# A change to a kernel

A Trainium2 kernel in raw Bass. Each change is traced through the code before it is run; then its result is given, and at the end why.

## The inputs

From the reference program:

~~~python
kernel_name = 'mk_adj_resnorm_d4_adj_r2_033fe9'
~~~

The reference program's inputs, by name, type and shape:

~~~text
x: float32 [4096, 128]
adj: float32 [4096, 4096]
L0_gnn_v_node_feats: float32 [4096, 128]
L0_gnn_uv_W1: float32 [128, 128]
L0_gnn_uv_b1: float32 [128]
L0_gnn_uv_W2: float32 [128, 128]
L0_gnn_uv_b2: float32 [128]
L0_gnn_uv_W3: float32 [128, 128]
L0_gnn_uv_b3: float32 [128]
L0_gnn_vu_W1: float32 [128, 128]
L0_gnn_vu_b1: float32 [128]
L0_gnn_vu_W2: float32 [128, 128]
L0_gnn_vu_b2: float32 [128]
L0_gnn_vu_W3: float32 [128, 128]
L0_gnn_vu_b3: float32 [128]
L1_gnn_W: float32 [128, 128]
L1_gnn_b: float32 [128]
L2_gnn_W: float32 [128, 128]
L2_gnn_b: float32 [128]
~~~

## The kernel

This version passes the check below. Parts that the changes do not touch are left out, as marked.

~~~python
from contextlib import ExitStack
from collections import namedtuple
import concourse.bass as bass
from concourse import mybir
NODES, FEATURES = 4096, 128
P = 128
BLOCK = 512
BLOCKS = NODES // BLOCK
HALF = BLOCKS // 2
TILES = BLOCK // P
NODE_TILES = NODES // P
GRANULE_TILES = 2
GRANULE = GRANULE_TILES * BLOCK
GRANULES_PER_BLOCK = TILES // GRANULE_TILES
RAW_SLOTS = 4
SPLIT_SLOTS = 4
LEAD = 3
ADJ_T = NODES // (TILES * BLOCK)
ADJ = ADJ_T + BLOCKS * BLOCKS
LN_EPS = 1e-5
LEAK = 0.01
# ... lines 22 to 38 stand in the diff
    Group(5, 1, 3, -1, (0, 1, 2, 3), (7, 6, 5, 4), (), False),
    Group(6, 0, 0, +1, (3, 2, 1, 0), (), (), True),
    Group(6, 1, 4, +1, (0, 1, 2, 3, 4, 5, 6, 7), (), (), False),
    Group(7, 0, 7, -1, (0, 1, 2, 3, 4, 5, 6, 7), (), (), False),
    Group(7, 1, 3, -1, (0, 1, 2, 3, 4, 5, 6, 7), (), (), False),
]
def blocks_of(group):
    return group.own + group.shared
def granules_of(group):
# ... lines 48 to 103 stand in the diff
    ds = bass.ds
    ctx = ExitStack()
    with ctx:
        def sb(name, shape, dt=f32):
            return ctx.enter_context(nc.sbuf_tensor(name, shape, dt))
        def bank_pair(name):
            return ctx.enter_context(nc.psum_tensor(name, [P, 2 * BLOCK], f32))
        def bank(name):
            return ctx.enter_context(nc.psum_tensor(name, [P, BLOCK], f32))
        def sem(name):
            return ctx.enter_context(nc.semaphore(name))
        raw = sb("raw", [P, RAW_SLOTS, TILES * BLOCK])
        mat_hi = sb("mat_hi", [P, SPLIT_SLOTS, GRANULE], f32r)
        mat_lo = sb("mat_lo", [P, SPLIT_SLOTS, GRANULE], f32r)
        u_hi = [sb(f"u_hi{k}", [P, NODES], f32r) for k in range(2)]
        u_lo = [sb(f"u_lo{k}", [P, NODES], f32r) for k in range(2)]
# ... lines 120 to 131 stand in the diff
        moments = sb("moments", [P, TILES, 2])
        wait_carrier = sb("wait_carrier", [P, 1])
        var_eps = sb("var_eps", [P, TILES])
        root = sb("root", [P, TILES])
        inv_root = sb("inv_root", [P, TILES])
        newton = sb("newton", [P, TILES])
        better_root = sb("better_root", [P, TILES])
        rstd = sb("rstd", [P, TILES])
        scale_out = sb("scale_out", [P, TILES])
        scale_in = sb("scale_in", [P, TILES])
# ... lines 142 to 150 left out
        conv1_scale = sb("conv1_scale", [P, NODE_TILES])
        conv2_scale = sb("conv2_scale", [P, NODE_TILES])
        col_sum = sb("col_sum", [P, NODE_TILES])
        col_zero = sb("col_zero", [P, NODE_TILES])
        col_safe = sb("col_safe", [P, NODE_TILES])
        col_inv = sb("col_inv", [P, NODE_TILES])
        col_not = sb("col_not", [P, NODE_TILES])
# ... lines 158 to 164 stand in the diff
        acc = bank_pair("acc")
        part = bank_pair("part")
        dense = [bank("dense0"), bank("dense1")]
        natural = bank("natural")
        projected = bank("projected")
        raw_loaded = [sem(f"raw_loaded{k}") for k in range(RAW_SLOTS)]
        x_loaded = [sem(f"x_loaded{k}") for k in range(BLOCKS)]
        constants_loaded = sem("constants_loaded")
        ones_set = sem("ones_set")
        hi_done = sem("hi_done")
        lo_done = sem("lo_done")
        granule_used = sem("granule_used")
        row_added = sem("row_added")
        evacuated = sem("evacuated")
        part_free = sem("part_free")
        dense_done = [sem(f"dense_done{k}") for k in range(3)]
        pre_ready = [sem(f"pre_ready{k}") for k in range(3)]
        act_ready = [sem(f"act_ready{k}") for k in range(3)]
# ... lines 183 to 189 stand in the diff
        normed = sem("normed")
        turned_done = sem("turned_done")
        turned_ready = sem("turned_ready")
        project_done = sem("project_done")
        saved = sem("saved")
        vector_step = sem("vector_step")
        degree_step = sem("degree_step")
        x_hi_ready = sem("x_hi_ready")
        x_split = sem("x_split")
        degree_summed = sem("degree_summed")
        degree_safe_ready = sem("degree_safe_ready")
        degree_root_ready = sem("degree_root_ready")
        degrees_ready = sem("degrees_ready")
        out_stored = sem("out_stored")
        def cols(block):
            return ds(block * BLOCK, BLOCK)
        def tile(t):
            return slice(t * P, (t + 1) * P)
        def bank_of(pair, n):
            return pair[:, ds((n & 1) * BLOCK, BLOCK)]
        def part_turn(turn):
            return before(turn.group, lambda g: 1 if g.shared else 0) + turn.i
        def partial_cols(turn):
            low = HALF if max(turn.group.first_out, turn.group.first_out + turn.group.step) >= HALF else 0
# ... lines 214 to 225 stand in the diff
                        sp.wait_ge(lo_done, GRANULES_PER_BLOCK * (number - RAW_SLOTS + 1))
                    sp.dma_start(raw[:, slot, :],
                                 stream[ds(turn.out * BLOCKS + (first + jb), 1), :, :].rearrange("o p n -> (o p) n"))\
                      .then_inc(raw_loaded[slot], 16)
            run_turns(sp, turn_loads)
        @block.gpsimd
        def _(pool):
            nc.gpsimd.memset(ones[:], 1.0).then_inc(ones_set, 1)
            pool.wait_ge(ones_set, 1)
            nc.gpsimd.memset(row_sums[:], 0.0).then_inc(row_added, 1)
            nc.gpsimd.memset(normed_n[:, 0:1], 0.0).then_inc(saved, 1)
            for sweep in range(KINDS.index(MLP_LAST), len(KINDS)):
                group = GROUPS[2 * sweep]
# ... lines 239 to 245 stand in the diff
                        pool.dma_start(out[ds(out_block, 1), :, :].rearrange("o p n -> (o p) n"),
                                       normed_n[:]).then_inc(out_stored, 16)
                        pool.wait_ge(out_stored, 16 * (i + 1))
                        nc.gpsimd.tensor_tensor(pool_scratch[:], ones[:], ones[:], ALU.add).then_inc(saved, 1)
# ... lines 250 to 265 stand in the diff
                slot = block_place % RAW_SLOTS
                if k % GRANULES_PER_BLOCK == 0:
                    act.wait_ge(raw_loaded[slot], 16 * (turn_block_round(turn) + block_place // RAW_SLOTS + 1))
                if not (isinstance(number, int) and number < SPLIT_SLOTS):
                    act.wait_ge(granule_used, number - SPLIT_SLOTS + 1)
                start = (k % GRANULES_PER_BLOCK) * GRANULE
                if not is_counted(turn, k):
                    nc.scalar.activation(mat_hi[:, k % SPLIT_SLOTS, :], raw[:, slot, start:start + GRANULE],
                                         ACT.Copy).then_inc(hi_done, 1)
                    return
                for t in range(GRANULE_TILES):
                    jt = blocks_of(turn.group)[block_place] * TILES + (k % GRANULES_PER_BLOCK) * GRANULE_TILES + t
                    done = nc.scalar.activation(
                        mat_hi[:, k % SPLIT_SLOTS, t * BLOCK:(t + 1) * BLOCK],
                        raw[:, slot, start + t * BLOCK:start + (t + 1) * BLOCK], ACT.Copy,
                        accum_out=col_sums[:, jt, ds(turn.out, 1)])
                done.then_inc(hi_done, 1)
# ... lines 283 to 313 stand in the diff
                elif step == "turned":
# ... lines 315 to 344 stand in the diff
                                         ACT.Copy).then_inc(part_free, 1)
# ... lines 346 to 352 stand in the diff
                                            x_res[:, c * BLOCK:(c + 1) * BLOCK], ACT.Copy)
                done.then_inc(x_hi_ready, 1)
            split_x(0)
            for k in range(LEAD):
                granule(first, k)
# ... lines 358 to 368 stand in the diff
            def granule(turn, k):
                number = turn.granule0 + k
                slot = (k // GRANULES_PER_BLOCK) % RAW_SLOTS
                start = (k % GRANULES_PER_BLOCK) * GRANULE
                dve.wait_ge(hi_done, number + 1)
                if is_counted(turn, k):
                    g = turn.group
                    adds_before = (before(g, lambda q: len(q.counted) * TILES)
                                   + turn.i * len(g.counted) * TILES
                                   + sorted(g.counted).index(k // GRANULES_PER_BLOCK) * TILES
                                   + (k % GRANULES_PER_BLOCK) * GRANULE_TILES)
                    for t in range(GRANULE_TILES):
                        dve.wait_ge(row_added, adds_before + t + 1)
                        nc.vector.tensor_tensor(row_sums[:, cols(turn.out)], row_sums[:, cols(turn.out)],
                                                raw[:, slot, start + t * BLOCK:start + (t + 1) * BLOCK],
                                                ALU.add).then_inc(row_added, 1)
# ... lines 385 to 400 stand in the diff
                    nc.vector.scalar_tensor_tensor(act_t[:], pre_t[:], LEAK, pre_t[:], ALU.mult,
                                                   ALU.max).then_inc(act_ready[k], 1)
                elif step == "moments":
                    dve.wait_ge(natural_done, e + 1)
                    x_here = x_res[:, cols(where)]
                    if kind != MLP_LAST:
                        dve.wait_ge(saved, norm_tail + 1)
# ... lines 408 to 440 stand in the diff
                        signalled(nc.vector.bn_aggr(moments[:, c, :], stats[:, c, :]))
                    wait_own()
                    nc.vector.tensor_scalar(var_eps[:], moments[:, :, 1], LN_EPS, None,
                                            ALU.add).then_inc(var_ready, 1)
                elif step == "norm":
                    dve.wait_ge(root_ready, norm_tail + 1)
                    signalled(nc.vector.reciprocal(inv_root[:], root[:]))
                    wait_own()
                    signalled(nc.vector.scalar_tensor_tensor(newton[:], var_eps[:], 0.5, inv_root[:],
                                                             ALU.mult, ALU.mult))
                    wait_own()
                    signalled(nc.vector.scalar_tensor_tensor(better_root[:], root[:], 0.5, newton[:],
# ... lines 453 to 464 stand in the diff
                    assert count[0] == VECTOR_STEPS[kind], (kind, count[0])
# ... lines 466 to 482 stand in the diff
                    steps[0] += 1
                    instruction.then_inc(degree_step, 1)
                    dve.wait_ge(degree_step, steps[0])
                dve.wait_ge(degree_summed, 1)
                chained(nc.vector.tensor_scalar(degree[:], projected[:, 0:NODE_TILES], 1.0, None, ALU.add))
                chained(nc.vector.tensor_scalar(is_zero[:], degree[:], 0.0, None, ALU.is_equal))
                nc.vector.tensor_tensor(degree_safe[:], degree[:], is_zero[:], ALU.add)\
# ... lines 490 to 499 left out
                chained(nc.vector.scalar_tensor_tensor(degree_work[:], degree_safe[:], 0.5, degree_inv[:],
                                                       ALU.mult, ALU.mult))
                chained(nc.vector.scalar_tensor_tensor(degree_better[:], degree_root[:], 0.5, degree_work[:],
                                                       ALU.mult, ALU.add))
                chained(nc.vector.tensor_tensor(root_or_zero[:], degree_better[:], not_zero[:], ALU.mult))
                chained(nc.vector.reciprocal(conv2_scale[:], root_or_zero[:]))
                chained(nc.vector.reciprocal(degree_inv[:], degree_better[:]))
# ... lines 507 to 529 stand in the diff
                nc.vector.tensor_tensor(u_lo[0][:, here], x_res[:, here], u_hi[0][:, here].bitcast(f32),
                                        ALU.subtract).then_inc(x_split, 1)
                if c == BLOCKS - 1:
                    dve.wait_ge(x_split, BLOCKS)
                    nc.vector.memset(inv_root[:], 0.0).then_inc(u_ready, 1)
            split_x(0)
            for k in range(LEAD):
                granule(first, k)
                split_x(k + 1)
            for c in range(LEAD + 1, BLOCKS):
# ... lines 540 to 572 stand in the diff
                    done.then_inc(natural_done, 1)
                elif step == "turn_x":
                    pe.wait_ge(normed, norm_tail + 1)
                    for c in range(TILES):
                        done = nc.tensor.transpose(dense[1][:, tile(c)], normed_n[:, tile(c)], ident[:])
                    done.then_inc(turned_done, 1)
                elif step == "project":
# ... lines 580 to 585 stand in the diff
                    done.then_inc(project_done, 1)
            def sum_degrees():
                counted = sum(HALF * TILES * len(g.counted) for g in GROUPS)
                assert counted == BLOCKS * NODE_TILES
                pe.wait_ge(row_added, counted + 1)
                pe.wait_ge(ones_set, 1)
                for t in range(NODE_TILES):
                    done = nc.tensor.matmul(projected[:, t:t + 1], row_sums[:, tile(t)], ones[:],
                                            start=True, stop=True)
# ... lines 595 to 601 stand in the diff
                    if turn.fresh:
                        pe.wait_ge(u_ready, n)
                if group.shared:
                    pe.wait_ge(part_free, part_turn(turn) + 1)
                acc_out, part_out = bank_of(acc, n), bank_of(part, n)
                last_own, last_shared = len(group.own) - 1, len(blocks_of(group)) - 1
                for k in range(turn.granules):
                    place = k // GRANULES_PER_BLOCK
                    jb, shared = blocks_of(group)[place], place > last_own
                    if k % GRANULES_PER_BLOCK == 0:
                        if isinstance(n, int) and n == 0:
                            pe.wait_ge(x_split, place + 1)
                        elif (turn.fresh and place == last_own) or (group.shared and place == last_shared):
                            pe.wait_ge(u_ready, n + 1)
                    pe.wait_ge(lo_done, turn.granule0 + k + 1)
                    for target, parity in ((acc_out, here), (part_out, there))[:1 + shared]:
                        first_place = len(group.own) if target is part_out else 0
                        for t in range(GRANULE_TILES):
                            jt = jb * TILES + (k % GRANULES_PER_BLOCK) * GRANULE_TILES + t
                            start = place == first_place and k % GRANULES_PER_BLOCK == 0 and t == 0
                            stop = k == turn.granules - 1 and t == GRANULE_TILES - 1
                            strip = slice(t * BLOCK, (t + 1) * BLOCK)
                            hi, lo = mat_hi[:, k % SPLIT_SLOTS, strip], mat_lo[:, k % SPLIT_SLOTS, strip]
                            nc.tensor.matmul(target, u_hi[parity][:, tile(jt)], hi, start=start, stop=False)
                            nc.tensor.matmul(target, u_hi[parity][:, tile(jt)], lo, start=False, stop=False)
# ... lines 627 to 640 stand in the diff
    import numpy as np
    import concourse.bacc as bacc
    from concourse.bass_utils import run_bass_kernel_spmd
    a, x = np.asarray(adj), np.asarray(x)
    strip = (-1, P, TILES * BLOCK)
    arrays = {
        "stream": np.concatenate([
            x.reshape(ADJ_T, -1, P, FEATURES).transpose(0, 2, 1, 3).reshape(strip),
# ... lines 649 to 666 left out
~~~

## The check

Each version is built for the chip and then run in the instruction-level simulator with its race detector on. The run must end, and the outputs must be finite and agree with the reference within bounds. A version can fail by a data race, a semaphore race, a deadlock, NaN or inf, wrong values, a read of memory that it has not written, or a refusal by the build. The simulator fills memory that was never written with NaN and refuses most reads of bytes that still belong to an earlier tile. The race detector takes semaphore waits and drains, with what follows from them, as order. Queue order serves between TensorE's matmuls and transposes, except in the row-tile case below; on another engine it does not order a compute instruction's write after an earlier compute instruction's read, whatever the distance. It also counts as data races, when nothing orders them, two engines on one PSUM bank and 32-partition quadrant, reads included; two matmuls from different row tiles of one tiling mode into one bank and quadrant; and two Pool instructions in which different Q7 cores both read or both write the same 16 partitions, the cores being counted from each operand's start partition. A wait on an engine's compute instruction covers its earlier compute instructions. Most reads of SBUF or PSUM bytes last written under another tensor's name are refused, padding included.

## Change 1, to the kernel above

~~~diff
--- before.py
+++ after.py
@@ -22,17 +22,18 @@
 MLP_U, MLP_LAST, CONV_1, CONV_2, HYPER = range(5)
 KINDS = [MLP_U, MLP_U, MLP_U, MLP_U, MLP_LAST, CONV_1, CONV_2, HYPER]
 FIRST_NORMED = BLOCKS * KINDS.index(MLP_LAST)
+FIRST_SCALED = BLOCKS * KINDS.index(CONV_1)
 DEGREE_TURN = FIRST_NORMED
 Group = namedtuple("Group", "sweep second first_out step own shared counted adds_partial")
 GROUPS = [
     Group(0, 0, 0, +1, (0, 1, 2, 3, 4, 5, 6, 7), (), (), False),
-    Group(0, 1, 4, +1, (4, 5, 6, 7), (0, 1, 2, 3), (6, 7), False),
+    Group(0, 1, 4, +1, (4, 5, 6, 7), (0, 1, 2, 3), (2, 3, 6, 7), False),
     Group(1, 0, 7, -1, (4, 5, 6, 7), (), (), True),
-    Group(1, 1, 3, -1, (0, 1, 2, 3), (7, 6, 5, 4), (4, 5, 6, 7), False),
-    Group(2, 0, 0, +1, (3, 2, 1, 0), (), (2, 3), True),
+    Group(1, 1, 3, -1, (0, 1, 2, 3), (7, 6, 5, 4), (2, 3, 4, 5), False),
+    Group(2, 0, 0, +1, (3, 2, 1, 0), (), (), True),
     Group(2, 1, 4, +1, (6, 7, 4, 5), (0, 1, 2, 3), (2, 3, 4, 5), False),
-    Group(3, 0, 7, -1, (4, 5, 6, 7), (), (2, 3), True),
-    Group(3, 1, 3, -1, (0, 1, 2, 3), (7, 6, 5, 4), (2, 3), False),
+    Group(3, 0, 7, -1, (4, 5, 6, 7), (), (), True),
+    Group(3, 1, 3, -1, (2, 3, 0, 1), (7, 6, 5, 4), (2, 3, 6, 7), False),
     Group(4, 0, 0, +1, (3, 2, 1, 0), (), (), True),
     Group(4, 1, 4, +1, (4, 5, 6, 7), (0, 1, 2, 3), (), False),
     Group(5, 0, 7, -1, (4, 5, 6, 7), (), (), True),
@@ -48,56 +49,89 @@
     return GRANULES_PER_BLOCK * len(blocks_of(group))
 def before(group, count):
     return sum(HALF * count(g) for g in GROUPS[:GROUPS.index(group)])
-Turn = namedtuple("Turn", "group i n out tail tail_out kind fresh last granules granule0 block0")
-def turn_of(group, i, fresh=False, last=False):
-    n = BLOCKS * group.sweep + HALF * group.second + i
+Turn = namedtuple("Turn", "group i n out tails fresh last granules granule0 block0")
+Tail = namedtuple("Tail", "kind n out sweep stage")
+ALL, FIRST, SECOND = range(3)
+LONG_TAILS = (MLP_LAST, CONV_1)
+def turn_of(group, i, last=False):
+    sweep, per_turn = group.sweep, granules_of(group)
+    fresh = isinstance(i, int) and i == 0 and not group.second
+    first_of_group = isinstance(i, int) and i == 0
+    n = BLOCKS * sweep + HALF * group.second + i
     out = group.first_out + group.step * i
-    kind = None if fresh and group.sweep == 0 else KINDS[group.sweep - 1 if fresh else group.sweep]
-    return Turn(group, i, n, out, n - 1, out if fresh else out - group.step, kind, fresh, last,
-                granules_of(group), before(group, granules_of) + i * granules_of(group),
+    tails = []
+    if fresh:
+        if sweep:
+            tails.append(Tail(KINDS[sweep - 1], n - 1, out, sweep - 1, ALL))
+    else:
+        kind = KINDS[sweep]
+        split = kind in LONG_TAILS
+        second_turn = isinstance(i, int) and i == 1 and not group.second
+        if split and not second_turn and (not group.second or first_of_group):
+            tails.append(Tail(kind, n - 2, out - 2 * group.step, sweep, SECOND))
+        tails.append(Tail(kind, n - 1, out - group.step, sweep, FIRST if split and not group.second else ALL))
+    return Turn(group, i, n, out, tails, fresh, last, per_turn,
+                before(group, granules_of) + i * per_turn,
                 before(group, lambda g: len(blocks_of(g))) + i * len(blocks_of(group)))
 def run_turns(eng, body):
     for group in GROUPS:
+        split = KINDS[group.sweep] in LONG_TAILS
         at_end = group is GROUPS[-1]
-        if not group.second:
-            body(turn_of(group, 0, fresh=True))
-        with eng.Fori(0 if group.second else 1, HALF - 1 if at_end else HALF) as i:
+        start = (int(split) if group.second else 1 + split)
+        for i in range(start):
+            body(turn_of(group, i))
+        with eng.Fori(start, HALF - 1 if at_end else HALF) as i:
             body(turn_of(group, i))
         if at_end:
             body(turn_of(group, HALF - 1, last=True))
-def tensor_places(turn):
-    if turn.kind == MLP_U:
+def tensor_places(turn, tail):
+    if tail.kind == MLP_U:
         return {"dense1": 0, "dense2": 2, "dense3": 4, "natural": 5 if turn.fresh else 6}
-    if turn.kind == MLP_LAST:
+    if tail.kind == MLP_LAST:
         start = {"dense1": 0, "dense2": 2, "dense3": 4}
+        if tail.stage == SECOND:
+            return {"turn_x": 5, "project": 6}
+        if tail.stage == FIRST:
+            return start | {"natural": 7}
         if turn.fresh:
             return start | {"natural": 5, "turn_x": 5, "project": 5}
-        if turn.granules == 8:
-            return start | {"natural": 6, "turn_x": 7, "project": 7}
-        return start | {"natural": 6, "turn_x": 10, "project": 11}
-    if turn.kind == CONV_1:
-        return {"natural": 0} | ({"turn_x": 4, "project": 5} if turn.fresh else {"turn_x": 5, "project": 6})
+        return start | {"natural": 7, "turn_x": 10, "project": 11}
+    if tail.kind == CONV_1:
+        if tail.stage == SECOND:
+            return {"turn_x": 0, "project": 2}
+        if tail.stage == FIRST:
+            return {"natural": 1}
+        return {"natural": 1} | ({"turn_x": 4, "project": 5} if turn.fresh else {"turn_x": 9, "project": 11})
     return {"natural": 0}
-def split_places(turn):
-    end = turn.granules + LEAD
-    if turn.kind == MLP_U:
+def split_places(turn, tail):
+    if tail.kind == MLP_U:
         return {"leaky1": 5, "leaky2": 7, "leaky3": 9, "operand": 10 if turn.fresh else 11}
-    if turn.kind == MLP_LAST:
-        start = {"scales": 3, "leaky1": 5, "leaky2": 7, "leaky3": 9}
-        if turn.granules == 8:
-            at = 10 if turn.fresh else end
-            return start | {"moments": at, "root": at, "norm": at, "turned": at, "operand": at}
-        return start | {"moments": 11, "root": 11, "norm": 12, "turned": 13, "operand": 14}
-    if turn.kind == CONV_1:
-        start = {"scales": 3, "moments": 4, "norm": 5, "root": 6}
-        return start | ({"turned": 9, "operand": 10} if turn.fresh else {"turned": 10, "operand": 11})
-    if turn.kind == CONV_2:
-        return {"scales": 3, "moments": 4, "norm": 5, "root": 6, "operand": 8}
-    return {"scales": 3, "moments": 4, "norm": 5, "root": 6}
-VECTOR_STEPS = {MLP_U: 0, MLP_LAST: 12, CONV_1: 18, CONV_2: 18, HYPER: 15}
-def vector_steps_before(kind, tail):
-    first = BLOCKS * KINDS.index(kind)
-    return sum(BLOCKS * VECTOR_STEPS[k] for k in KINDS[:KINDS.index(kind)]) + (tail - first) * VECTOR_STEPS[kind]
+    if tail.kind == MLP_LAST:
+        start = {"leaky1": 4, "leaky2": 7, "leaky3": 9}
+        if tail.stage == SECOND:
+            return {"scale_in": 4, "moments": 4, "root": 6, "norm": 6, "turned": 10, "operand": 11}
+        if tail.stage == FIRST:
+            return start
+        if turn.fresh:
+            return start | {"scale_in": 4, "moments": 10, "root": 10, "norm": 10, "turned": 10, "operand": 10}
+        return start | {"scale_in": 12, "moments": 12, "root": 12, "norm": 12, "turned": 14, "operand": 15}
+    if tail.kind == CONV_1:
+        if tail.stage == SECOND:
+            return {"scale_in": 3, "turned": 4, "operand": 6}
+        if tail.stage == FIRST:
+            return {"scale_out": 3, "moments": 5, "root": 7, "norm": 8}
+        if turn.fresh:
+            return {"scale_out": 3, "scale_in": 3, "moments": 4, "root": 6, "norm": 5, "turned": 9, "operand": 10}
+        return {"scale_out": 3, "moments": 5, "root": 8, "norm": 8, "scale_in": 9, "turned": 13, "operand": 15}
+    if tail.kind == CONV_2:
+        return {"scale_out": 3, "moments": 4, "root": 6, "norm": 6, "operand": 8}
+    return {"scale_out": 3, "moments": 4, "root": 6, "norm": 6}
+def steps_at(turn, places, order, k):
+    return [(tail, step) for tail in turn.tails for step in order if places(turn, tail).get(step) == k]
+VECTOR_STEPS = {MLP_U: 0, MLP_LAST: 12, CONV_1: 16, CONV_2: 17, HYPER: 15}
+def vector_steps_before(tail):
+    kinds = KINDS[:tail.sweep]
+    return sum(BLOCKS * VECTOR_STEPS[k] for k in kinds) + (tail.n - BLOCKS * tail.sweep) * VECTOR_STEPS[tail.kind]
 def gnn_stack(nc, stream, weights, mlp_biases, conv_biases, identity, out):
     f32, f32r = mybir.dt.float32, mybir.dt.float32r
     ALU, ACT, AX = mybir.AluOpType, mybir.ActivationFunctionType, mybir.AxisListType
@@ -120,12 +154,14 @@
         partial = sb("partial", [P, HALF * BLOCK])
         x_res = sb("x_res", [P, NODES])
         row_sums = sb("row_sums", [P, NODES])
+        u_own = row_sums
         col_sums = sb("col_sums", [P, NODE_TILES, BLOCKS])
         out_t = sb("out_t", [P, BLOCK])
         pre_t = sb("pre_t", [P, BLOCK])
         act_t = sb("act_t", [P, BLOCK])
         sum_n = sb("sum_n", [P, BLOCK])
         conv_n = sb("conv_n", [P, BLOCK])
+        x_bias = sb("x_bias", [P, BLOCK])
         normed_n = sb("normed_n", [P, BLOCK])
         normed_t = sb("normed_t", [P, BLOCK])
         stats = sb("stats", [P, TILES, 6])
@@ -158,7 +194,7 @@
         hyper_scale = sb("hyper_scale", [P, NODE_TILES])
         w = sb("w", [P, 8, FEATURES])
         b_mlp = sb("b_mlp", [P, 6])
-        b_conv = sb("b_conv", [P, 2, FEATURES])
+        b_conv = sb("b_conv", [P, TILES + 1, FEATURES])
         ident = sb("ident", [P, P])
         ones = sb("ones", [P, 1])
         pool_scratch = sb("pool_scratch", [P, 1])
@@ -183,7 +219,10 @@
         natural_done = sem("natural_done")
         u_hi_ready = sem("u_hi_ready")
         u_ready = sem("u_ready")
-        scales_ready = sem("scales_ready")
+        scale_out_ready = sem("scale_out_ready")
+        scale_in_ready = sem("scale_in_ready")
+        u_own_ready = sem("u_own_ready")
+        x_bias_ready = sem("x_bias_ready")
         var_ready = sem("var_ready")
         root_ready = sem("root_ready")
         rstd_ready = sem("rstd_ready")
@@ -214,12 +253,19 @@
             return cols(turn.out - low)
         def is_counted(turn, k):
             return k < turn.granules and k // GRANULES_PER_BLOCK in turn.group.counted
+        CONSTANTS = 16 * (3 + TILES + 1)
         block = ctx.enter_context(nc.Block())
         @block.sync
         def _(sp):
+            def load_x(c):
+                sp.dma_start(x_res[:, c * BLOCK:(c + 1) * BLOCK],
+                             stream[c // TILES, :, (c % TILES) * BLOCK:(c % TILES + 1) * BLOCK])\
+                  .then_inc(x_loaded[c], 16)
             def turn_loads(turn):
                 first = ADJ if turn.group.sweep == len(KINDS) - 1 else ADJ_T
                 for place, jb in enumerate(blocks_of(turn.group)):
+                    if turn.fresh and turn.group.sweep == 0:
+                        load_x(place)
                     number = turn.block0 + place
                     slot = place % RAW_SLOTS
                     if not (isinstance(number, int) and number < RAW_SLOTS):
@@ -239,7 +285,15 @@
                 with pool.Fori(0, BLOCKS) as i:
                     tail = BLOCKS * sweep - FIRST_NORMED + i
                     out_block = group.first_out + group.step * i
+                    if KINDS[sweep] == CONV_1:
+                        pool.wait_ge(normed, tail)
+                        pool.wait_ge(saved, tail + 1)
+                        nc.gpsimd.tensor_tensor(x_bias[:], x_res[:, cols(out_block)],
+                                                b_conv[:, 0:TILES, :].rearrange("p t f -> p (t f)"),
+                                                ALU.add).then_inc(x_bias_ready, 1)
                     pool.wait_ge(normed, tail + 1)
+                    if KINDS[sweep] == CONV_1:
+                        nc.gpsimd.tensor_tensor(pool_scratch[:], ones[:], ones[:], ALU.add)
                     if KINDS[sweep] != HYPER:
                         nc.gpsimd.tensor_copy(x_res[:, cols(out_block)], normed_n[:]).then_inc(saved, 1)
                     else:
@@ -250,16 +304,6 @@
             pool.wait_ge(out_stored, 16 * BLOCKS)
         @block.scalar
         def _(act):
-            for c in range(BLOCKS):
-                act.dma_start(x_res[:, c * BLOCK:(c + 1) * BLOCK],
-                              stream[c // TILES, :, (c % TILES) * BLOCK:(c % TILES + 1) * BLOCK])\
-                   .then_inc(x_loaded[c], 16)
-            act.dma_start(w[:], weights).then_inc(constants_loaded, 16)
-            act.dma_start(b_mlp[:], mlp_biases).then_inc(constants_loaded, 16)
-            act.dma_start(ident[:], identity).then_inc(constants_loaded, 16)
-            for k in range(2):
-                act.dma_start(b_conv[:, k, :], conv_biases[k, :].partition_broadcast(P))\
-                   .then_inc(constants_loaded, 16)
             def granule(turn, k):
                 number = turn.granule0 + k
                 block_place = k // GRANULES_PER_BLOCK
@@ -283,31 +327,30 @@
             def turn_block_round(turn):
                 g = turn.group
                 return before(g, lambda q: len(blocks_of(q))) // RAW_SLOTS + turn.i * (len(blocks_of(g)) // RAW_SLOTS)
-            def tail_step(turn, step):
-                e, kind = turn.tail, turn.kind
+            def tail_step(tail, step):
+                e, kind = tail.n, tail.kind
                 norm_tail = e - FIRST_NORMED
-                sweep = turn.group.sweep - (1 if turn.fresh else 0)
                 if step in ("leaky1", "leaky2", "leaky3"):
                     k = int(step[-1]) - 1
-                    bias = (sweep % 2) * 3 + k
+                    bias = (tail.sweep % 2) * 3 + k
                     act.wait_ge(dense_done[k], e + 1)
                     nc.scalar.activation(pre_t[:], dense[k % 2][:], ACT.Identity,
                                          bias=b_mlp[:, bias:bias + 1]).then_inc(pre_ready[k], 1)
-                elif step == "scales":
+                elif step == "scale_out":
+                    act.wait_ge(normed, norm_tail)
+                    table = {CONV_1: conv1_scale, CONV_2: conv2_scale, HYPER: hyper_scale}[kind]
+                    nc.scalar.activation(scale_out[:], table[:, ds(tail.out * TILES, TILES)],
+                                         ACT.Copy).then_inc(scale_out_ready, 1)
+                elif step == "scale_in":
                     if kind == MLP_LAST:
                         act.wait_ge(degrees_ready, 1)
-                    if kind == HYPER:
-                        act.wait_ge(normed, norm_tail)
+                    table = {MLP_LAST: conv1_scale, CONV_1: conv2_scale}[kind]
+                    if norm_tail_is_first(norm_tail):
+                        made = nc.scalar.activation(scale_in[:], table[:, ds(tail.out * TILES, TILES)], ACT.Copy)
                     else:
-                        act.wait_ge(u_ready, e + 1)
-                    made = None
-                    if kind in (CONV_1, CONV_2, HYPER):
-                        table = {CONV_1: conv1_scale, CONV_2: conv2_scale, HYPER: hyper_scale}[kind]
-                        made = nc.scalar.activation(scale_out[:], table[:, ds(turn.tail_out * TILES, TILES)], ACT.Copy)
-                    if kind in (MLP_LAST, CONV_1):
-                        table = {MLP_LAST: conv1_scale, CONV_1: conv2_scale}[kind]
-                        made = nc.scalar.activation(scale_in[:], table[:, ds(turn.tail_out * TILES, TILES)], ACT.Copy)
-                    made.then_inc(scales_ready, 1)
+                        act.wait_ge(u_own_ready, norm_tail)
+                        made = nc.scalar.activation(scale_in[:], table[:, ds(tail.out * TILES, TILES)], ACT.Copy)
+                    made.then_inc(scale_in_ready, 1)
                 elif step == "root":
                     act.wait_ge(var_ready, norm_tail + 1)
                     nc.scalar.activation(root[:], var_eps[:], ACT.Sqrt).then_inc(root_ready, 1)
@@ -315,30 +358,43 @@
                     act.wait_ge(turned_done, norm_tail + 1)
                     nc.scalar.activation(normed_t[:], dense[1][:], ACT.Copy).then_inc(turned_ready, 1)
                 elif step == "operand":
-                    target = u_hi[(sweep + 1) % 2]
+                    target = u_hi[(tail.sweep + 1) % 2]
                     if kind == MLP_U:
                         act.wait_ge(natural_done, e + 1)
-                        done = nc.scalar.activation(target[:, cols(turn.tail_out)], natural[:], ACT.Copy)
+                        source = natural[:]
                     elif kind == CONV_2:
                         act.wait_ge(normed, norm_tail + 1)
-                        done = nc.scalar.activation(target[:, cols(turn.tail_out)], normed_n[:], ACT.Copy)
+                        source = normed_n[:]
                     else:
                         act.wait_ge(project_done, norm_tail + 1)
-                        act.wait_ge(scales_ready, norm_tail + 1)
+                        act.wait_ge(scale_in_ready, norm_tail + 1)
                         for c in range(TILES):
                             done = nc.scalar.activation(
-                                target[:, ds(turn.tail_out * BLOCK + c * P, P)], projected[:, tile(c)],
+                                u_own[:, ds(tail.out * BLOCK + c * P, P)], projected[:, tile(c)],
                                 ACT.Copy, scale=scale_in[:, c:c + 1])
-                    done.then_inc(u_hi_ready, 1)
+                        done.then_inc(u_own_ready, 1)
+                        act.wait_ge(u_own_ready, norm_tail + 1)
+                        source = u_own[:, cols(tail.out)]
+                    nc.scalar.activation(target[:, cols(tail.out)], source, ACT.Copy).then_inc(u_hi_ready, 1)
+            def norm_tail_is_first(norm_tail):
+                return isinstance(norm_tail, int) and norm_tail == 0
+            def load_constants():
+                act.dma_start(b_mlp[:], mlp_biases).then_inc(constants_loaded, 16)
+                act.dma_start(w[:], weights).then_inc(constants_loaded, 16)
+                act.dma_start(ident[:], identity).then_inc(constants_loaded, 16)
+                for k in range(TILES + 1):
+                    act.dma_start(b_conv[:, k, :], conv_biases[k // TILES, :].partition_broadcast(P))\
+                       .then_inc(constants_loaded, 16)
             def split_turn(turn):
-                places = split_places(turn) if turn.kind is not None else {}
-                order = ("scales", "leaky1", "leaky2", "leaky3", "root", "turned", "operand")
+                order = ("scale_out", "scale_in", "leaky1", "leaky2", "leaky3", "root", "turned", "operand")
                 for k in range(LEAD, turn.granules + LEAD + 1):
-                    for step in order:
-                        if places.get(step) == k:
-                            tail_step(turn, step)
+                    for tail, step in steps_at(turn, split_places, order, k):
+                        tail_step(tail, step)
                     if k < turn.granules + (0 if turn.last else LEAD):
                         granule(turn, k)
+                if not turn.group.adds_partial:
+                    act.wait_ge(granule_used, turn.granule0 + turn.granules)
+                    nc.scalar.activation(out_t[:], bank_of(acc, turn.n), ACT.Copy).then_inc(evacuated, 1)
                 if turn.group.shared:
                     act.wait_ge(granule_used, turn.granule0 + turn.granules)
                     nc.scalar.activation(partial[:, partial_cols(turn)], bank_of(part, turn.n),
@@ -346,7 +402,7 @@
                 if isinstance(turn.n, int) and turn.n == DEGREE_TURN:
                     act.wait_ge(degree_safe_ready, 1)
                     nc.scalar.activation(degree_root[:], degree_safe[:], ACT.Sqrt).then_inc(degree_root_ready, 1)
-            first = turn_of(GROUPS[0], 0, fresh=True)
+            first = turn_of(GROUPS[0], 0)
             def split_x(c):
                 act.wait_ge(x_loaded[c], 16)
                 done = nc.scalar.activation(u_hi[0][:, c * BLOCK:(c + 1) * BLOCK],
@@ -358,11 +414,12 @@
                 split_x(k + 1)
             for c in range(LEAD + 1, BLOCKS):
                 split_x(c)
-            act.wait_ge(constants_loaded, 16 * 5)
-            nc.scalar.activation(root[:], b_mlp[:, 0:TILES], ACT.Copy).then_inc(part_free, 2)
+            load_constants()
+            nc.scalar.activation(root[:], x_res[:, 0:TILES], ACT.Copy).then_inc(part_free, 2)
+            act.wait_ge(constants_loaded, CONSTANTS)
             run_turns(act, split_turn)
-            finale = turn_of(GROUPS[-1], HALF)
-            for step in ("scales", "root"):
+            finale, = turn_of(GROUPS[-1], HALF).tails
+            for step in ("scale_out", "root"):
                 tail_step(finale, step)
         @block.vector
         def _(dve):
@@ -385,16 +442,15 @@
                 nc.vector.tensor_tensor(mat_lo[:, k % SPLIT_SLOTS, :], raw[:, slot, start:start + GRANULE],
                                         mat_hi[:, k % SPLIT_SLOTS, :].bitcast(f32),
                                         ALU.subtract).then_inc(lo_done, 1)
-            def tail_step(turn, step, count):
-                e, kind, where = turn.tail, turn.kind, turn.tail_out
+            def tail_step(tail, step, count):
+                e, kind, where = tail.n, tail.kind, tail.out
                 norm_tail = e - FIRST_NORMED
-                sweep = turn.group.sweep - (1 if turn.fresh else 0)
-                here, there = sweep % 2, (sweep + 1) % 2
+                there = (tail.sweep + 1) % 2
                 def signalled(instruction):
                     count[0] += 1
                     instruction.then_inc(vector_step, 1)
                 def wait_own():
-                    dve.wait_ge(vector_step, vector_steps_before(kind, e) + count[0])
+                    dve.wait_ge(vector_step, vector_steps_before(tail) + count[0])
                 if step in ("leaky1", "leaky2", "leaky3"):
                     k = int(step[-1]) - 1
                     dve.wait_ge(pre_ready[k], e + 1)
@@ -408,33 +464,29 @@
                     if kind == MLP_LAST:
                         signalled(nc.vector.tensor_tensor(sum_n[:], natural[:], x_here, ALU.add))
                     elif kind in (CONV_1, CONV_2):
-                        signalled(nc.vector.tensor_tensor(sum_n[:], natural[:],
-                                                          u_hi[here][:, cols(where)].bitcast(f32), ALU.add))
+                        signalled(nc.vector.tensor_tensor(conv_n[:], natural[:], u_own[:, cols(where)], ALU.add))
                         wait_own()
-                        signalled(nc.vector.tensor_tensor(conv_n[:], sum_n[:],
-                                                          u_lo[here][:, cols(where)].bitcast(f32), ALU.add))
-                        wait_own()
-                        dve.wait_ge(scales_ready, norm_tail + 1)
+                        dve.wait_ge(scale_out_ready, e - FIRST_SCALED + 1)
+                        if kind == CONV_1:
+                            dve.wait_ge(x_bias_ready, e - FIRST_SCALED + 1)
                         for c in range(TILES):
                             signalled(nc.vector.scalar_tensor_tensor(
                                 sum_n[:, tile(c)], conv_n[:, tile(c)], scale_out[:, c:c + 1],
-                                b_conv[:, kind - CONV_1, :], ALU.mult, ALU.add))
-                        wait_own()
-                        if kind == CONV_1:
-                            signalled(nc.vector.tensor_tensor(conv_n[:], sum_n[:], x_here, ALU.add))
-                        else:
-                            signalled(nc.vector.scalar_tensor_tensor(conv_n[:], sum_n[:], 0.0, x_here,
+                                x_bias[:, tile(c)] if kind == CONV_1 else b_conv[:, TILES, :],
+                                ALU.mult, ALU.add))
+                        if kind == CONV_2:
+                            wait_own()
+                            signalled(nc.vector.scalar_tensor_tensor(sum_n[:], sum_n[:], 0.0, x_here,
                                                                      ALU.max, ALU.add))
                     else:
-                        dve.wait_ge(scales_ready, norm_tail + 1)
+                        dve.wait_ge(scale_out_ready, e - FIRST_SCALED + 1)
                         for c in range(TILES):
                             signalled(nc.vector.scalar_tensor_tensor(
                                 sum_n[:, tile(c)], natural[:, tile(c)], scale_out[:, c:c + 1],
                                 x_res[:, ds(where * BLOCK + c * P, P)], ALU.mult, ALU.add))
-                    summed = conv_n if kind in (CONV_1, CONV_2) else sum_n
                     wait_own()
                     for c in range(TILES):
-                        signalled(nc.vector.bn_stats(stats[:, c, :], summed[:, tile(c)]))
+                        signalled(nc.vector.bn_stats(stats[:, c, :], sum_n[:, tile(c)]))
                     wait_own()
                     nc.vector.memset(wait_carrier[:], 0.0)
                     for c in range(TILES):
@@ -453,12 +505,16 @@
                                                              ALU.mult, ALU.add))
                     wait_own()
                     dve.wait_ge(saved, norm_tail + 1)
+                    turned = KINDS.index(CONV_2) * BLOCKS - FIRST_NORMED
+                    if kind in LONG_TAILS and not (isinstance(norm_tail, int) and norm_tail == 0):
+                        dve.wait_ge(turned_done, norm_tail)
+                    elif kind not in LONG_TAILS:
+                        dve.wait_ge(turned_done, turned)
                     rstd_made = nc.vector.reciprocal(rstd[:], better_root[:])
                     rstd_made.then_inc(rstd_ready, 1)
                     dve.wait_ge(rstd_ready, norm_tail + 1)
-                    summed = conv_n if kind in (CONV_1, CONV_2) else sum_n
                     for c in range(TILES):
-                        done = nc.vector.tensor_scalar(normed_n[:, tile(c)], summed[:, tile(c)],
+                        done = nc.vector.tensor_scalar(normed_n[:, tile(c)], sum_n[:, tile(c)],
                                                        moments[:, c, 0:1], rstd[:, c:c + 1],
                                                        ALU.subtract, ALU.mult)
                     done.then_inc(normed, 1)
@@ -466,17 +522,9 @@
                 elif step == "operand":
                     dve.wait_ge(u_hi_ready, e + 1)
                     high, low = u_hi[there], u_lo[there]
-                    if kind in (MLP_U, CONV_2):
-                        source = natural if kind == MLP_U else normed_n
-                        done = nc.vector.tensor_tensor(low[:, cols(where)], source[:],
-                                                       high[:, cols(where)].bitcast(f32), ALU.subtract)
-                    else:
-                        for c in range(TILES):
-                            here_c = ds(where * BLOCK + c * P, P)
-                            done = nc.vector.scalar_tensor_tensor(
-                                low[:, here_c], projected[:, tile(c)], scale_in[:, c:c + 1],
-                                high[:, here_c].bitcast(f32), ALU.mult, ALU.subtract)
-                    done.then_inc(u_ready, 1)
+                    source = {MLP_U: natural[:], CONV_2: normed_n[:]}.get(kind, u_own[:, cols(where)])
+                    nc.vector.tensor_tensor(low[:, cols(where)], source, high[:, cols(where)].bitcast(f32),
+                                            ALU.subtract).then_inc(u_ready, 1)
             def degrees():
                 steps = [0]
                 def chained(instruction):
@@ -507,23 +555,20 @@
                 nc.vector.tensor_tensor(conv1_scale[:], degree_inv[:], not_zero[:], ALU.mult)\
                   .then_inc(degrees_ready, 1)
             def split_turn(turn):
-                places = split_places(turn) if turn.kind is not None else {}
-                count = [0]
+                order = ("leaky1", "leaky2", "leaky3", "moments", "norm", "operand")
+                counts = {tail.stage: [0] for tail in turn.tails}
                 for k in range(LEAD, turn.granules + LEAD + 1):
-                    for step in ("leaky1", "leaky2", "leaky3", "moments", "norm", "operand"):
-                        if places.get(step) == k:
-                            tail_step(turn, step, count)
+                    for tail, step in steps_at(turn, split_places, order, k):
+                        tail_step(tail, step, counts[tail.stage])
                     if k < turn.granules + (0 if turn.last else LEAD):
                         granule(turn, k)
-                dve.wait_ge(granule_used, turn.granule0 + turn.granules)
                 if turn.group.adds_partial:
+                    dve.wait_ge(granule_used, turn.granule0 + turn.granules)
                     nc.vector.tensor_tensor(out_t[:], bank_of(acc, turn.n), partial[:, partial_cols(turn)],
                                             ALU.add).then_inc(evacuated, 1)
-                else:
-                    nc.vector.tensor_copy(out_t[:], bank_of(acc, turn.n)).then_inc(evacuated, 1)
                 if isinstance(turn.n, int) and turn.n == DEGREE_TURN:
                     degrees()
-            first = turn_of(GROUPS[0], 0, fresh=True)
+            first = turn_of(GROUPS[0], 0)
             def split_x(c):
                 dve.wait_ge(x_hi_ready, c + 1)
                 here = slice(c * BLOCK, (c + 1) * BLOCK)
@@ -540,33 +585,32 @@
                 split_x(c)
             nc.vector.memset(newton[:], 0.0).then_inc(evacuated, 1)
             run_turns(dve, split_turn)
-            finale = turn_of(GROUPS[-1], HALF)
+            finale, = turn_of(GROUPS[-1], HALF).tails
             count = [0]
             for step in ("moments", "norm"):
                 tail_step(finale, step, count)
         @block.tensor
         def _(pe):
-            def tail_step(turn, step):
-                e, kind = turn.tail, turn.kind
+            def tail_step(tail, step):
+                e, kind = tail.n, tail.kind
                 norm_tail = e - FIRST_NORMED
-                sweep = turn.group.sweep - (1 if turn.fresh else 0)
                 if step in ("dense1", "dense2", "dense3"):
                     k = int(step[-1]) - 1
                     if k == 0:
                         pe.wait_ge(evacuated, e + 2)
                     else:
                         pe.wait_ge(act_ready[k - 1], e + 1)
-                    nc.tensor.matmul(dense[k % 2][:], w[:, (sweep % 2) * 3 + k, :], (act_t if k else out_t)[:],
+                    nc.tensor.matmul(dense[k % 2][:], w[:, (tail.sweep % 2) * 3 + k, :], (act_t if k else out_t)[:],
                                      start=True, stop=True).then_inc(dense_done[k], 1)
                 elif step == "natural":
                     if kind in (MLP_U, MLP_LAST):
                         pe.wait_ge(act_ready[2], e + 1)
                     else:
                         pe.wait_ge(evacuated, e + 2)
-                    if kind == HYPER:
+                    if kind == MLP_U or isinstance(norm_tail, int) and norm_tail == 0:
+                        pe.wait_ge(u_ready, e + 1)
+                    else:
                         pe.wait_ge(normed, norm_tail)
-                    else:
-                        pe.wait_ge(u_ready, e + 1)
                     source = act_t if kind in (MLP_U, MLP_LAST) else out_t
                     for c in range(TILES):
                         done = nc.tensor.transpose(natural[:, tile(c)], source[:, tile(c)], ident[:])
@@ -580,6 +624,8 @@
                     pe.wait_ge(turned_ready, norm_tail + 1)
                     if kind == MLP_LAST:
                         pe.wait_ge(degrees_ready, 1)
+                    if not (isinstance(norm_tail, int) and norm_tail == 0):
+                        pe.wait_ge(u_own_ready, norm_tail)
                     for c in range(TILES):
                         done = nc.tensor.matmul(projected[:, tile(c)], normed_t[:, tile(c)],
                                                 w[:, 6 if kind == MLP_LAST else 7, :], start=True, stop=True)
@@ -595,7 +641,6 @@
                 done.then_inc(degree_summed, 1)
             def products(turn):
                 group, n = turn.group, turn.n
-                places = tensor_places(turn) if turn.kind is not None else {}
                 here, there = group.sweep % 2, (group.sweep + 1) % 2
                 if not (isinstance(n, int) and n == 0):
                     pe.wait_ge(evacuated, n)
@@ -627,14 +672,15 @@
                             done = nc.tensor.matmul(target, u_lo[parity][:, tile(jt)], hi,
                                                     start=False, stop=stop)
                     done.then_inc(granule_used, 1)
-                    for step in ("dense1", "dense2", "dense3", "natural", "turn_x", "project"):
-                        if places.get(step) == k:
-                            tail_step(turn, step)
+                    if isinstance(n, int) and n == 0 and k == turn.granules - 1:
+                        pe.wait_ge(constants_loaded, CONSTANTS)
+                    order = ("dense1", "dense2", "dense3", "natural", "turn_x", "project")
+                    for tail, step in steps_at(turn, tensor_places, order, k):
+                        tail_step(tail, step)
                     if k == LEAD and isinstance(n, int) and n == DEGREE_TURN:
                         sum_degrees()
-            pe.wait_ge(constants_loaded, 16 * 5)
             run_turns(pe, products)
-            tail_step(turn_of(GROUPS[-1], HALF), "natural")
+            tail_step(turn_of(GROUPS[-1], HALF).tails[0], "natural")
 def kernel(x, adj, L0_gnn_v_node_feats, L0_gnn_uv_W1, L0_gnn_uv_b1, L0_gnn_uv_W2, L0_gnn_uv_b2,
            L0_gnn_uv_W3, L0_gnn_uv_b3, L0_gnn_vu_W1, L0_gnn_vu_b1, L0_gnn_vu_W2, L0_gnn_vu_b2,
            L0_gnn_vu_W3, L0_gnn_vu_b3, L1_gnn_W, L1_gnn_b, L2_gnn_W, L2_gnn_b):
~~~

### Trace

1. The diff, hunk by hunk.
- GROUPS: `counted` places and the own order of group (3,1) change; `FIRST_SCALED` is new.
- `Turn`/`Tail`, `turn_of`, `run_turns`, `tensor_places`, `split_places`: a turn may carry two tails, and long tails (MLP_LAST, CONV_1) split into FIRST and SECOND.
- Buffers: `u_own` is a second name for `row_sums`; `x_bias` [P, 512] is new; `b_conv` grows to 5 rows.
- Semaphores: `scales_ready` becomes `scale_out_ready` and `scale_in_ready`; `u_own_ready` and `x_bias_ready` are new.
- SP: the `x_res` loads move here, into `turn_loads` of the first turn.
- Pool: `x_bias` is computed in CONV_1.
- ACT: loses the x loads; constants load later; new steps, `u_own` writes and the evacuation of `acc` when no partial is added.
- DVE: sums read `u_own`; the evacuation and its `granule_used` wait stay only with `adds_partial`.
- PE: `natural` and `project` waits change; the constants wait moves to the end of turn 0.

2. Do the counted places still cover every (out, block) pair once? Outs 4..7: group (0,1) gives blocks 6,7,2,3; group (2,1), order 6,7,4,5,0,1,2,3, places 2..5, gives 4,5,0,1. Outs 3..0: group (1,1) places 2..5 give 2,3,7,6; group (3,1), order 2,3,0,1,7,6,5,4, places 2,3,6,7, gives 0,1,5,4. All eight each. The total is 4·4·16 = 256 = `BLOCKS * NODE_TILES`, so the assert holds.

3. Tails by hand. Turn 33 has FIRST of 32; turn 34 has SECOND of 32 and FIRST of 33; turn 36 has SECOND of 34 (out 4-2 = 2) and ALL of 35 (out 3); turn 40 has ALL of 39, out 7. Every tail gets one first and one second part, with the right block.

4. The `x_res` loads on SP. The new lines are `if turn.fresh and turn.group.sweep == 0:` / `load_x(place)`, ahead of `if not (isinstance(number, int) and number < RAW_SLOTS):` / `sp.wait_ge(lo_done, GRANULES_PER_BLOCK * (number - RAW_SLOTS + 1))` and the raw load. For turn 0, `i` is 0, so `fresh` is true and `block0` is 0. `GRANULES_PER_BLOCK` is 4 // 2 = 2. SP's order is therefore:
 - places 0..3: x 0 with raw 0, up to x 3 with raw 3, no wait;
 - place 4: x 4, wait `lo_done` >= 2, raw 4;
 - place 5: x 5, wait `lo_done` >= 4, raw 5;
 - place 6: x 6, wait >= 6, raw 6;
 - place 7: x 7, wait >= 8, raw 7.
 SP waits in its own program, so x 6 is issued only once `lo_done` is at least 4.

5. Who needs x 6, and what precedes that need? ACT's start is `split_x(0)`, then for k = 0, 1, 2 `granule(first, k)` and `split_x(k + 1)`, then `for c in range(LEAD + 1, BLOCKS): split_x(c)`, that is c = 4, 5, 6, 7. Each begins `act.wait_ge(x_loaded[c], 16)`. `load_constants()` and `run_turns(act, split_turn)` come after this loop. So ACT has signalled `hi_done` three times (granules 0, 1, 2) when it meets `split_x(6)`. Granule 3 belongs to `split_turn`, whose loop starts at `k = LEAD` = 3, behind the loop over c.

6. How far can `lo_done` get meanwhile? Its only printed increment is in DVE's `granule`, behind `dve.wait_ge(hi_done, number + 1)`. DVE runs granules 0, 1, 2 before `run_turns`, then `split_x(4)` and on, which waits `x_hi_ready` from ACT. DVE's granule 3 needs `hi_done` 4 and lies in `run_turns(dve, split_turn)`. `lo_done` therefore stands at 3. PE does not increment it, and Pool does not either.

7. Could 3 satisfy SP's place 5? The wait is `2 * (5 - 4 + 1)` = 4, so 3 fails. Could another queue load x 6? The old ACT loop of eight `x_res` loads is removed by the diff, and the remaining ACT loads are the constants, placed later. The circle is: SP at `lo_done` >= 4 waits for DVE's granule 3; that waits for ACT's granule 3; that stands behind `split_x(6)`; that waits for `x_loaded[6]`, which SP has not issued. x 5 itself goes out, since `lo_done` 2 is reached, so ACT stops exactly at c = 6. DVE stops at its own `split_x(6)` on `x_hi_ready` 7. PE has used granules 0..2 and waits for `lo_done` 4. The Trainium skill's page on debugging hangs names this shape: an unsatisfiable set of semaphore waits.

8. Does the old start show the contrast? Before, ACT issued all eight x loads with no wait on `lo_done`, so `split_x(7)` depended only on DMA completion. The new order makes x 6 and x 7 depend on granules 3 and 5.

9. `evacuated` now has two incrementers. PE's `dense1` or `natural` in turn n waits for `evacuated` n + 1 before the turn's last `granule_used`, so evacuations n-1 and n are ordered; the memset of `newton` is ahead of DVE's granule 3, which PE needs. No race shows there. `out_t` written by ACT after DVE follows the same chain.

10. `dense[1]` in turn 36: `dense2` (PE k=2) writes it, `dense3` at k=4 waits `act_ready[1]`, so `leaky2` has read it before `turn_x` at k=5. That closes. `natural` at k=7 waits `normed`, after DVE's moments read. `u_own` over `row_sums` is first written after `project`, which waits `degrees_ready`, so the degree matmuls have read the sums.

11. Weighing. New operands are SBUF fp32 on Pool and DVE, one PSUM input for `conv_n`, so no refusal is seen. Any later race would need turns that are never reached. The block of steps 4 to 7 holds on every schedule, in the first turn, before any uninitialised value or conflict could matter. The forecast is a deadlock: SP at `lo_done` >= 4, ACT at `x_loaded[6]`.

Verdict before the run: it deadlocks (chance of passing: 2 in 100).

### Result

The version deadlocked.

~~~text
DeadlockException: Deadlock detected!
simulate(): machine quiescent with 31 timeline(s) still parked — deadlock:
  core 0 I-11933: parked on SemWait { wait: SyncWait { sync_type: semaphore, id: 139, ant_name: Some("normed"), wait_mode: sem_ge_reg, wait_value: None, wait_reg: Some("Pool_tmp_1665") }, receive_overhead_ns: 8 }
  core 0 I-1767: parked on SemWait { wait: SyncWait { sync_type: semaphore, id: 110, ant_name: Some("x_loaded6"), wait_mode: sem_ge_imm, wait_value: Some(16), wait_reg: None }, receive_overhead_ns: 8 }
  core 0 I-4673: parked on SemWait { wait: SyncWait { sync_type: semaphore, id: 146, ant_name: Some("x_hi_ready"), wait_mode: sem_ge_imm, wait_value: Some(7), wait_reg: None }, receive_overhead_ns: 7 }
[cut]
~~~

## Trying a fix

Steps 4 to 7 found this: `x_loaded6` >= 16 is ACT's `split_x(6)`, `x_hi_ready` >= 7 DVE's. `normed` is Pool downstream; SP's line is likely in the cut part. The repair must issue x 4 to 7 before SP's first `lo_done` wait, still on SP.

~~~diff
--- before.py
+++ after.py
@@ -266,5 +266,9 @@
                 for place, jb in enumerate(blocks_of(turn.group)):
                     if turn.fresh and turn.group.sweep == 0:
-                        load_x(place)
+                        if place < RAW_SLOTS:
+                            load_x(place)
+                        elif place == RAW_SLOTS:
+                            for c in range(RAW_SLOTS, BLOCKS):
+                                load_x(c)
                     number = turn.block0 + place
                     slot = place % RAW_SLOTS
~~~

At place 4 SP now issues x 4 to x 7 before waiting for `lo_done` 2. Each block is still loaded once with its own semaphore, so ACT can leave its loop over c and reach granule 3. No count or space total changes. The risk is a fault in turns not reached before: split tails, `u_own`, the dropped `u_ready` waits. The orders followed through `normed`, `u_own_ready` and `lo_done` close, so a pass is likelier than not. Chance of passing: 80 in 100.

The patched version passed the check.

The run confirms that the circle is gone and that no second fault stood behind it under the simulator; it was not run on a chip. The patch cures the fault: SP still issues every x load, and no wait was removed or loosened. It gives up only the interleaving of x 5 to x 7 with raw 5 to raw 7, since these x loads now precede raw 4. No other printed place needs the same mend. The try's "must" asks too much: it would be enough that x 6 and x 7 go out ahead of SP's wait for `lo_done` 4, since x 4 and x 5 were already issued in the failing version (not run).

## Why change 1 failed

A queue's later load cannot pass an earlier wait of its own; this follows from the order of the code in `turn_loads`. Before the change, ACT issued all eight x loads with no `lo_done` wait in front of them, which protected `split_x`. A chip would hang too (not run), since the circle holds on every schedule; the Trainium skill's page on debugging hangs lists unsatisfiable semaphore waits as a cause.

The trace in hindsight. Steps 4 to 7 decided it, and their numbers hold on a recount.

Step 3 is false in "Every tail gets one first and one second part": in sweep 4 only tails 32, 33 and 34 are split, while 35 to 39 run whole as `ALL`; sweep 5 does the same, with only 40 to 42 split.

The trace named no second fault. The patched version, which differs from the failing one only in the x loads, met no race over `evacuated`, `dense[1]` or `u_own` in the simulator.

To carry over. When loads move to a queue that also waits on semaphores, compute each wait's value and check that it can be reached without any load issued behind that wait.
